# A change to a kernel

A Trainium2 kernel in raw Bass. Each change is traced through the code before it is run; then its result is given, and at the end why.

## The inputs

The reference program's inputs, by name, type and shape:

~~~text
L0_attn_x: float32 [2, 1024, 128]
L0_attn_w_cq: float32 [128, 96]
L0_attn_g_qnorm: float32 [96]
L0_attn_w_dq_nope: float32 [96, 512]
L0_attn_w_dq_rope: float32 [96, 1024]
L0_attn_w_ckv: float32 [128, 32]
L0_attn_g_kvnorm: float32 [32]
L0_attn_w_dk_nope: float32 [32, 512]
L0_attn_w_dv: float32 [32, 512]
L0_attn_w_krope: float32 [128, 64]
L0_attn_w_imp: float32 [128, 1]
L0_attn_w_selk: float32 [128, 1536]
L0_attn_w_selv: float32 [128, 512]
L0_attn_w_wink: float32 [128, 1536]
L0_attn_w_winv: float32 [128, 512]
L0_attn_w_gate: float32 [128, 3]
L0_attn_w_proj: float32 [512, 128]
L0_ffn_wqkv: float32 [2, 128, 1536]
L0_ffn_q_scale: float32 [2, 64]
L0_ffn_k_scale: float32 [2, 64]
L0_ffn_wo: float32 [2, 512, 128]
L0_ffn_ln_g: float32 [2, 128]
L0_ffn_ln_b: float32 [2, 128]
L0_ffn_w1: float32 [2, 128, 682]
L0_ffn_b1: float32 [2, 682]
L0_ffn_w2: float32 [2, 341, 128]
L0_ffn_b2: float32 [2, 128]
~~~

## The kernel

This version passes the check below. Parts that the changes do not touch are left out, as marked.

~~~python
from contextlib import ExitStack
import numpy as np
import concourse.bass as bass
from concourse import mybir
from concourse.alu_op_type import AluOpType as ALU
F32 = mybir.dt.float32
F32R = mybir.dt.float32r
BF16 = mybir.dt.bfloat16
ACT = mybir.ActivationFunctionType
AX = mybir.AxisListType
P = 128
B, T, C = 2, 1024, 128
NT = B * T // P
TB = T // P
H = 16
HEADS = H
NOPE, ROPE, VD = 32, 64, 32
QK = NOPE + ROPE
HALF = ROPE // 2
KEEP = 32
QL, KVL = 96, 32
NBR = 3
BANK = 512
NEG = -1.0e30
DEPTH, FH, FD, WIN = 2, 8, 64, 64
# ... lines 26 to 42 left out
def wait_apart(eng, S, sem, value):
    wait_past(eng, sem, value)
    eng.sem_inc(S(f"passed_{eng.engine.name}"), 1)
def prepare(nc, ins, K, ps, S):
    with ExitStack() as ctx:
        def sb(name, shape, dt=F32):
            return ctx.enter_context(nc.sbuf_tensor(name, shape, dt))
# ... lines 50 to 64 left out
        cosn = sb("cosn", [P, TB, HALF])
        sinn = sb("sinn", [P, TB, HALF])
        iota = sb("iota", [P, KEEP])
        onehot3 = sb("onehot3", [99, 3])
# ... lines 69 to 71 left out
        srec = sb("srec", [P, 2, NT])
        sqj = sb("sqj", [P, QL])
        zq = sb("zq", [P, NT, QL])
        zk = sb("zk", [P, NT, ROPE + KVL])
        ra = sb("ra", [P, TB, HALF])
        rb = sb("rb", [P, TB, HALF])
        sc = sb("sc", [33, T])
# ... lines 79 to 82 left out
        one1 = sb("one1", [33, 1])
# ... lines 84 to 91 left out
        block = ctx.enter_context(nc.Block())
        res, yT, nqT, kcT = K["res"], K["yT"], K["nqT"], K["kcT"]
# ... lines 94 to 109 left out
        def _(sp):
            for c in range(4):
                sp.dma_start(res[:, 4 * c:4 * c + 4, :], x_v[:, 4 * c:4 * c + 4, :]).then_inc(S(f"x_loaded{c}"), 16)
            for dst, src in consts:
                sp.dma_start(dst, src).then_inc(S("consts_loaded"), 16)
        ALLC = 16 * len(consts)
        @block.vector
        def _(dve):
            for t in range(NT):
                if t % 4 == 0:
                    dve.wait_ge(S(f"x_loaded{t // 4}"), 16)
                dve.bn_stats(stats[:, t, :], res[:, t, :]).then_inc(S("ln_stats"), 1)
# ... lines 122 to 125 left out
            dve.tensor_scalar(rstd[:], mv[:, :, 1], 1e-5, None, ALU.add).then_inc(S("ln_var"), 1)
            dve.wait_ge(S("ln_std"), 1)
            dve.reciprocal(rstd[:], std[:]).then_inc(S("ln_rstd"), 1)
            dve.wait_ge(S("ln_rstd"), 1)
            for t in range(NT):
# ... lines 131 to 141 stand in the diff
                dve.tensor_copy(z[:, t, :], ps[:, 4 + t % 2, 0:QL + KVL + ROPE]).then_inc(S("lat_copied"), 1)
            for b in range(B):
                dve.wait_ge(S("yT"), 2 * b + 2)
                dve.tensor_reduce(ysum[:, b:b + 1], yT[:, T * b:T * (b + 1)], AX.X, ALU.add).then_inc(S("ysum"), 1)
            for b in range(B):
                for c in range(2):
                    i = 2 * b + c
                    dve.wait_ge(S("imp_full"), i + 1)
                    if i == 0:
                        dve.wait_ge(S("sc_zero"), 1)
                    dve.tensor_copy(sc[32 * b:32 * b + 1, BANK * c:BANK * (c + 1)],
                                    ps[32 * b:32 * b + 1, 6 + c, :]).then_inc(S("imp_copied"), 1)
            dve.wait_ge(S("squares"), 2 * NT)
            dve.tensor_scalar(sroot[:, 0, :], ssq[:, 0, :], 1.0 / QL, 1e-6, ALU.mult, ALU.add).then_inc(S("msq"), 1)
            dve.tensor_scalar(sroot[:, 1, :], ssq[:, 1, :], 1.0 / KVL, 1e-6, ALU.mult, ALU.add).then_inc(S("msq"), 1)
            dve.wait_ge(S("rms"), 1)
            dve.reciprocal(srec[:], sroot[:]).then_inc(S("rrms"), 1)
            dve.wait_ge(S("rrms"), 1)
            dve.wait_ge(S("lat_copied"), NT)
            dve.tensor_tensor(zq[:], z[:, :, 0:QL], srec[:, 0, :].unsqueeze(2).to_broadcast([P, NT, QL]),
# ... lines 162 to 182 stand in the diff
                if r:
                    dve.wait_ge(S("top_round"), r)
                dve.max(top[:, r, :], cur).then_inc(S("top_found"), 1)
                dve.wait_ge(S("top_found"), r + 1)
                dve.match_replace(scw[:, r % 2, :], top[:, r, :], cur, -3.0e38).then_inc(S("top_round"), 1)
                cur = scw[:, r % 2, :]
# ... lines 189 to 195 stand in the diff
            dve.tensor_tensor(selm[:], rank[:], selm[:], ALU.mult).then_inc(S("rank1"), 1)
            dve.wait_ge(S("rank1"), 1)
            dve.tensor_scalar(rank[:], selm[:], -1.0, None, ALU.add).then_inc(S("rank2"), 1)
            dve.wait_ge(S("rankn_full"), 1)
            for b in range(B):
                tt = slice(TB * b, TB * (b + 1))
                dve.tensor_copy(rkn[:, tt], ps[:, 6 - 2 * b, tt]).then_inc(S("rankn"), 1)
# ... lines 203 to 206 left out
            dve.tensor_copy(K["selT"][:], ps[:, 7, 0:B * KEEP]).then_inc(S("selT"), 1)
            dve.wait_ge(S("gate_full"), 1)
            dve.tensor_scalar(gl[:], ps[0:96, 5, 0:B * 3].rearrange("p (b g) -> p b g", b=B), 1.0 / T, None,
                              ALU.mult).then_inc(S("gl"), 1)
# ... lines 211 to 213 left out
            dve.tensor_tensor(ge[:], gl[:], gm[:].unsqueeze(2).to_broadcast([96, B, 3]), ALU.subtract).then_inc(S("gd"), 1)
            dve.wait_ge(S("gexp"), 1)
            dve.tensor_reduce(gs[:], gl[:], AX.X, ALU.add).then_inc(S("gs"), 1)
# ... lines 217 to 219 left out
            for n, g in enumerate((0, 2, 1)):
                rows = slice(32 * n, 32 * n + 32)
                dve.tensor_tensor(K["gcol"][rows, :], gl[rows, :, g], gr[rows, :], ALU.mult).then_inc(S("gcol"), 1)
            for i in range(4):
                b, c = i // 2, i % 2
                cols = slice(BANK * c, BANK * (c + 1))
# ... lines 226 to 235 stand in the diff
            act.activation(std[:], rstd[:], ACT.Sqrt).then_inc(S("ln_std"), 1)
            for g in range(4):
                act.wait_ge(S("yT_full"), g + 1)
                act.activation(yT[:, BANK * g:BANK * (g + 1)], ps[:, g, :], ACT.Copy).then_inc(S("yT"), 1)
            for t in range(NT):
                act.wait_ge(S("lat_copied"), t + 1)
                for n, (o, w) in enumerate(((0, QL), (QL, KVL))):
                    if 2 * t + n:
                        act.wait_ge(S("squares"), 2 * t + n)
                    act.activation(sqj[:, 0:w], z[:, t, o:o + w], ACT.Square,
                                   accum_out=ssq[:, n, t:t + 1]).then_inc(S("squares"), 1)
            act.wait_ge(S("wdvT_full"), 1)
            act.activation(wdvT[:].rearrange("p g d -> p (g d)"), ps[:, 0, 0:H // 4 * KVL], ACT.Copy).then_inc(S("wdvT"), 1)
            for r in range(4):
                act.wait_ge(S("wvo_full"), r + 1)
                act.activation(K["wvo"][:, :, r, :], ps[0:KVL, r, :].rearrange("p (g c) -> p g c", c=C), ACT.Copy,
                               scale=gkv0[:]).then_inc(S("wvo"), 1)
            act.wait_ge(S("msq"), 2)
            act.activation(sroot[:], sroot[:], ACT.Sqrt).then_inc(S("rms"), 1)
            act.wait_ge(S("gqs"), 1)
            for g in range(4):
                act.wait_ge(S("nq_full"), g + 1)
                act.activation(nqT[:, BANK * g:BANK * (g + 1)], ps[0:QL, g, :], ACT.Copy, scale=gqs[:]).then_inc(S("nqT"), 1)
            for i in range(4):
                b, c = i // 2, i % 2
                act.wait_ge(S("kc_full"), i + 1)
                act.activation(kcT[64:96, BANK * i:BANK * (i + 1)], ps[64:96, i, :], ACT.Copy, scale=gkv[64:96, :]).then_inc(S("kcT"), 1)
                act.activation(K["kH1"][b][0:ROPE, BANK * c:BANK * (c + 1)], ps[0:ROPE, i, :], ACT.Copy).then_inc(S("krH"), 1)
            act.wait_ge(S("gd"), 1)
            act.activation(gl[:], ge[:], ACT.Exp).then_inc(S("gexp"), 1)
        @block.tensor
        def _(pe):
            ident = K["ident"]
            pe.wait_ge(S("consts_loaded"), ALLC)
# ... lines 270 to 274 left out
            for t in range(NT):
                if t % 4 == 0:
                    pe.wait_ge(S("yT"), t // 4 + 1)
                if t >= 2:
                    pe.wait_ge(S("lat_copied"), t - 1)
# ... lines 280 to 297 left out
            pe.wait_ge(S("lat_copied"), NT)
# ... lines 299 to 308 left out
            pe.wait_ge(S("zk"), 1)
            pe.wait_ge(S("kr_rot"), 2 * B)
# ... lines 311 to 317 left out
            pe.wait_ge(S("one1"), 1)
# ... lines 319 to 329 left out
class Ring:
    def __init__(self, first, loop, last):
        self.head = [len(first[k::RING]) for k in range(RING)]
        self.per = [len(loop[k::RING]) for k in range(RING)]
        self.place = {"first": {n: i for i, n in enumerate(first)}, "loop": {n: i for i, n in enumerate(loop)},
                      "last": {n: i for i, n in enumerate(last)}}
    def at(self, kind, slot, item):
        i = self.place[kind][item]
        k = i % RING
        return k, (i // RING if kind == "first" else self.head[k] + self.per[k] * slot + i // RING)
# ... lines 340 to 345 stand in the diff
    return pairs + [((a,), j, c) for a in (0, 1) for j in range(TB) for c in range(1 + (j >= 4))
                    if ((0, 1), j, c) not in pairs]
def timeline():
    mx = [("mx", *x) for x in score_tiles()]
    S = [("S", i) for i in range(TB)]
    W = [("W", i) for i in range(TB)]
    steps = [("q",), S[0], ("k",), ("qh",), S[1], ("n",), W[0], ("kh",), ("v",), S[2], W[1], ("a2s",), ("k2",)]
    steps += mx[0:4] + [("a2o",), S[3], W[2]] + mx[4:8] + [S[4], W[3]] + mx[8:12] + [S[5], W[4]]
    steps += mx[12:15] + [S[6], W[5]] + mx[15:17] + [S[7], W[6], ("mx2",)] + mx[17:19] + [W[7], ("invert",)]
    steps += mx[19:] + [("mt",), ("norm",), ("wp",)]
    return steps
def is_coming(step):
    return step[0] in COMING or step[0] in ("mx", "mx2")
# ... lines 359 to 372 left out
def latent_attention(nc, ins, K, ps, S, before, later):
    steps = timeline()
    first = [s for s in steps if is_coming(s)]
    last = [s for s in steps if not is_coming(s)]
    ring = Ring(items_of(first), items_of(steps), items_of(last))
    which = {"first": first, "loop": steps, "last": last}
    with ExitStack() as ctx:
        def sb(name, shape, dt=F32):
            return ctx.enter_context(nc.sbuf_tensor(name, shape, dt))
# ... lines 382 to 409 left out
        cN, wvo = K["cN"], K["wvo"].rearrange("p g r c -> p (g r) c")
        res, yT, nqT, kcT, ones = K["res"], K["yT"], K["nqT"], K["kcT"], K["ones"]
        cosT, sinT, ident, selT = K["cosT"], K["sinT"], K["ident"], K["selT"]
# ... lines 413 to 415 left out
        block = ctx.enter_context(nc.Block())
# ... lines 417 to 431 left out
        NLOAD = 16 * 9
# ... lines 433 to 444 left out
        def _(sp):
            for name in ("weighted", "out_read"):
                sp.sem_inc(S(name), CREDIT)
            before.clear(sp)
            for dst, src in head_loads(0):
                sp.dma_start(dst, src).then_inc(S("head_loaded"), 16)
            for dst, src in output_weights(0):
                sp.dma_start(dst, src).then_inc(S("wp_loaded"), 16)
            for dst, src in later:
                sp.dma_start(dst, src).then_inc(S("later_loaded"), 16)
            def slot(kind, s, h, b):
                u, ub = s + 1, 1 - b
                if kind != "first" and b == 1 and kind != "last":
                    sp.wait_ge(S("wpg_done"), 2 * h + 2)
                    for dst, src in output_weights(h + 1):
                        sp.dma_start(dst, src).then_inc(S("wp_loaded"), 16)
                if kind == "loop" and b == 0 and not (isinstance(h, int) and h == HEADS - 1):
                    k, n = ring.at(kind, s, ("k2",))
                    sp.wait_ge(full[k], n + 1)
                    for dst, src in head_loads(h + 1):
                        sp.dma_start(dst, src).then_inc(S("head_loaded"), 16)
                if kind != "last":
                    k, n = ring.at(kind, s, ("mt",))
                    sp.wait_ge(free[k], n + 1)
                    for n in range(NBR):
                        sp.dma_start(qH[ub][96 + n:97 + n, :].bitcast(F32).rearrange("a (j p) -> a j p", p=P),
                                     mT[TB * n:TB * (n + 1), :].bitcast(F32)).then_inc(S(f"maxrows{ub}"), 16)
            run_slots(sp, slot)
            if later:
                sp.wait_ge(S("later_loaded"), 16 * len(later))
        @block.tensor
        def _(pe):
            def slot(kind, s, h, b):
                u, ub = s + 1, 1 - b
                hu = h + 1 if b == 1 else h
# ... lines 480 to 493 left out
                def weighted(i):
                    k, n = ring.at(kind, s, ("S", 1, i, 1))
                    pe.wait_ge(free[k], n + 1)
                    pe.wait_ge(S("probs"), 2 * (TB * s + i + 1))
                    if i == 0:
                        pe.wait_ge(S("out_read"), CREDIT + s)
                    for c, lo, hi in pieces(i):
                        stop = (i == TB - 1) or (i == 3 and hi == BANK)
                        for g, (a, lhsT) in enumerate(((0, cN[:, TB * b + i, :]), (1, V[b][:, i, :]),
                                                       (0, ones[:]), (1, ones[:]))):
                            mm = pe.matmul(out_ps[32 * g:32 * g + 32, lo:hi], lhsT, pr[a][i % NPR][:, lo:hi],
                                           start=(i == 0), stop=stop)
# ... lines 506 to 513 stand in the diff
                                      start=True, stop=True).then_inc(full[k], 1)
                    elif op == "k":
                        for c in range(2):
                            k = take((op, c))
                            pe.matmul(bank(k)[0:QK, :], wk[:], yT[:, T * ub + BANK * c:T * ub + BANK * (c + 1)],
# ... lines 519 to 532 left out
                    elif op == "k2":
# ... lines 534 to 536 left out
                        pe.matmul(bank(k)[0:KEEP, 64:64 + VD], sel, wvs[:], start=True, stop=True).then_inc(full[k], 1)
                    elif op == "mx":
                        _, branches, j, c = step
# ... lines 540 to 560 left out
                    elif op == "mt":
                        k = take(step)
                        pe.wait_ge(S("mneg"), u + 1)
                        pe.transpose(bank(k)[0:NBR * TB, 0:P], mneg[:].rearrange("p a j -> p (a j)"), ident[:]).then_inc(full[k], 1)
# ... lines 565 to 601 left out
        def _(act):
# ... lines 603 to 667 left out
        def _(pool):
            def slot(kind, s, h, b):
                u, ub = s + 1, 1 - b
                for step in which[kind]:
                    op = step[0]
                    if op in ("qh", "kh"):
                        o, f, t, hi, lo = ("q", qf, qt, qH[ub], qL_[ub]) if op == "qh" else ("k", kf, kt, kH[1][ub], kL[1][ub])
                        pool.wait_ge(S(f"{o}terms"), 4 * (u + 1))
                        for c in range(2):
                            k, n = ring.at(kind, s, (o, c))
                            pool.wait_ge(free[k], n + 1)
                        pool.tensor_tensor(f[0:ROPE, :], f[0:ROPE, :], t[:], ALU.add).then_inc(S(f"{o}rot"), 1)
                        pool.wait_ge(S("qH_done" if op == "qh" else "kHw_done"), 2 * (u + 1))
                        pool.tensor_tensor(lo[:], f[:], hi[0:QK, :].bitcast(F32), ALU.subtract).then_inc(
                            S("qL_done" if op == "qh" else "kLw_done"), 1)
                    elif op == "S":
                        i = step[1]
                        for a in range(2):
                            k, n = ring.at(kind, s, ("S", a, i, pieces(i)[0][0]))
                            wait_apart(pool, S, free[k], n + 1)
                            d = pr[a][i % NPR][:, P * i:P * (i + 1)]
                            pool.affine_select(out=d, in_=d, pattern=[[1, P]], compare_op=ALU.is_ge, fill=0.0, base=0,
                                               channel_multiplier=-1).then_inc(S("probs"), 1)
                    elif op == "a2o":
                        wait_apart(pool, S, S("wp_loaded"), 48 * (h + 1))
                        pool.tensor_scalar(wpg[b][:], wp[:], K["gcol"][:, b:b + 1], None, ALU.mult).then_inc(S("wpg_done"), 1)
            run_slots(pool, slot)
        @block.vector
        def _(dve):
            def slot(kind, s, h, b):
# ... lines 698 to 702 left out
                for step in which[kind]:
                    op = step[0]
                    if op in ("q", "k"):
                        f, t = (qf, qt) if op == "q" else (kf, kt)
                        wait_past(dve, S("qL_done" if op == "q" else "kLw_done"), u)
                        for c in range(2):
# ... lines 709 to 713 left out
                            dve.tensor_tensor(t[HALF:ROPE, cols], bank(k)[0:HALF, :], sinT[0:HALF, cols], ALU.mult).then_inc(free[k], 1)
                    elif op == "n":
                        for c in range(2):
# ... lines 717 to 719 left out
                            dve.tensor_tensor(kL[0][ub][64:96, cols], bank(k)[64:96, :], kH[0][ub][64:96, cols].bitcast(F32),
                                              ALU.subtract).then_inc(free[k], 1)
                    elif op == "k2":
# ... lines 723 to 725 left out
                        dve.tensor_tensor(k2f[0:ROPE, :], kk[0:ROPE, :], cosT[:, 0:KEEP], ALU.mult).then_inc(x, 1)
                        dve.tensor_tensor(k2t[0:HALF, :], kk[HALF:ROPE, :], sinT[HALF:ROPE, 0:KEEP], ALU.mult).then_inc(x, 1)
                        dve.tensor_tensor(k2t[HALF:ROPE, :], kk[0:HALF, :], sinT[0:HALF, 0:KEEP], ALU.mult).then_inc(x, 1)
                        dve.tensor_copy(k2f[64:96, :], kk[64:96, :]).then_inc(x, 1)
                        dve.tensor_copy(V2[ub][:, 0:VD], bank(k)[0:KEEP, 64:64 + VD]).then_inc(x, 1)
                        dve.wait_ge(x, 6 * u + 5)
                        dve.tensor_tensor(k2f[0:ROPE, :], k2f[0:ROPE, :], k2t[:], ALU.add).then_inc(free[k], 1)
# ... lines 733 to 735 left out
                        dve.tensor_tensor(kL[2][ub][:], k2f[:], kH[2][ub][0:QK, :].bitcast(F32), ALU.subtract).then_inc(S("k2_done"), 1)
                    elif op == "mx":
                        _, branches, j, c = step
# ... lines 739 to 753 left out
                    elif op == "a2o":
                        for c in range(2):
# ... lines 756 to 758 left out
                            dve.tensor_tensor(tO[b][64:96, cols], bank(k)[64:96, :], rD[64:96, cols], ALU.mult).then_inc(free[k], 1)
                    elif op == "norm":
                        dve.wait_ge(S("rD01"), s + 1)
                        dve.tensor_tensor(tO[b][0:64, :], out_ps[0:64, :], rD[0:64, :], ALU.mult).then_inc(S("out_read"), 1)
                    elif op == "wp":
                        for c in range(2):
                            k = filled((op, c))
                            rows = res[:, TB * b + 4 * c:TB * b + 4 * (c + 1), :].rearrange("p t c -> p (t c)")
                            dve.tensor_tensor(rows, bank(k), rows, ALU.add).then_inc(free[k], 1)
# ... lines 768 to 772 left out
    for kind, steps in steps_of_kind.items():
# ... lines 774 to 779 left out
    def at(kind, slot, step, nth=0):
# ... lines 781 to 783 left out
def ffn_weights(ins, F):
# ... lines 785 to 789 left out
    for l in range(DEPTH):
        loads.append((F["lg"][:, l:l + 1], ins["L0_ffn_ln_g"][l].rearrange("(p a) -> p a", a=1)))
        loads.append((F["lb"][:, l:l + 1], ins["L0_ffn_ln_b"][l].rearrange("(p a) -> p a", a=1)))
        loads.append((F["b2"][:, l, :], ins["L0_ffn_b2"][l:l + 1, :].to_broadcast([P, C])))
        for c, (o, w) in enumerate(HCH):
            loads.append((F["w2"][0:w, l, c, :], ins["L0_ffn_w2"][l, o:o + w, :]))
            for half in range(2):
                loads.append((F["b1"][0:w, l, 3 * half + c:3 * half + c + 1],
                              ins["L0_ffn_b1"][l, HID * half + o:HID * half + o + w].rearrange("(p a) -> p a", a=1)))
    return loads
def ffn_begin(nc, ins, F, ps, S, before):
# ... lines 801 to 814 stand in the diff
            for n, name in ((0, "L0_ffn_q_scale"), (2, "L0_ffn_k_scale")):
                row = ins[name][l:l + 1, :]
                loads.append((gains[:, l, n, :], row.to_broadcast([P, FD])))
                loads.append((gains[:, l, n + 1, 0:HALF], row[:, HALF:FD].to_broadcast([P, HALF])))
                loads.append((gains[:, l, n + 1, HALF:FD], row[:, 0:HALF].to_broadcast([P, HALF])))
        block = ctx.enter_context(nc.Block())
        @block.sync
        def _(sp):
            before.clear(sp)
            for dst, src in loads:
                sp.dma_start(dst, src).then_inc(S("tables_loaded"), 16)
        @block.gpsimd
        def _(pool):
            pool.memset(F["minus_half"][:], -0.5).then_inc(S("zeroed"), 1)
            pool.memset(F["kT"][3][:], 0.0).then_inc(S("zeroed"), 1)
            pool.memset(F["vN"][3][:], 0.0).then_inc(S("zeroed"), 1)
# ... lines 831 to 841 stand in the diff
            act.activation(sd[:], va[:], ACT.Sqrt).then_inc(S("f_std"), 1)
        @block.vector
        def _(dve):
            for t in range(NT):
                dve.bn_stats(stats[:, t, :], res[:, t, :]).then_inc(S("f_stats"), 1)
            for t in range(NT):
                dve.wait_ge(S("f_stats"), t + 1)
                dve.bn_aggr(mv[:, t, :], stats[:, t, :]).then_inc(S("f_aggr"), 1)
            dve.wait_ge(S("f_aggr"), NT)
            dve.tensor_scalar(va[:], mv[:, :, 1], 1e-5, None, ALU.add).then_inc(S("f_var"), 1)
            dve.wait_ge(S("f_std"), 1)
            dve.reciprocal(rs[:], sd[:]).then_inc(S("f_rstd"), 1)
            dve.wait_ge(S("f_rstd"), 1)
            for t in range(NT):
# ... lines 856 to 865 stand in the diff
def window_attention(nc, F, ps, l, S):
    steps = window_order()
    kinds = {"first": [s for s in steps if s[0] == "a"], "loop": steps, "last": [s for s in steps if s[0] == "b"]}
    at = bank_uses(kinds, {"ah": (0,), "bw": (0,), "bx": (0,), "aq0": (1,), "aq1": (2,), "aq2": (3,), "at0": (1,),
                           "at1": (2,), "bs0": (4, 5), "bs1": (4, 5), "bt0": (6,), "bt1": (7,), "bt2": (6,), "bt3": (7,),
                           "bv0": (3,)})
    with ExitStack() as ctx:
        def sb(name, shape, dt=F32):
            return ctx.enter_context(nc.sbuf_tensor(f"{name}_l{l}", shape, dt))
        xa = sb("xa", [P, C])
# ... lines 876 to 891 left out
        xf, tabs, flags, ident, shift, edge = (F[k] for k in ("xf", "tabs", "flags", "ident", "shift", "edge"))
        near, starts = F["near"], F["starts"]
        kT, vN, sm, wqkv, wo = F["kT"], F["vN"], F["sm"], F["wqkv"], F["wo"]
        block = ctx.enter_context(nc.Block())
# ... lines 896 to 907 left out
        def prev(kind, t, step, nth=0):
# ... lines 909 to 911 left out
        def _(sp):
            for k in range(8):
                sp.sem_inc(free[k], CREDIT)
        @block.tensor
        def _(pe):
# ... lines 917 to 997 left out
        def _(act):
# ... lines 999 to 1035 left out
        def _(pool):
            def slot(kind, t, r):
                for step in kinds[kind]:
                    if step == "as":
                        pool.wait_ge(S("clipped"), t + 1)
                        pool.tensor_tensor(rn[:], ss[:], F["minus_half"][:], ALU.pow).then_inc(S("rn"), 1)
                    elif step in ("ar0", "ar1"):
                        n = int(step[2])
                        pool.wait_ge(S("cos_terms"), 2 * t + n + 1)
                        k, m = prev(kind, t, f"aq{n}")
                        pool.wait_ge(free[k], CREDIT + m + 1)
                        pool.tensor_tensor(qk[n][:], qk[n][:], qs[n][:], ALU.add).then_inc(S("rotated"), 1)
            run_slots(pool, slot)
        @block.vector
        def _(dve):
            def slot(kind, t, r):
# ... lines 1052 to 1056 left out
                for step in kinds[kind]:
                    if step == "ax":
                        dve.tensor_copy(xa[:], xf[:, t + 1, :]).then_inc(S("x_copied"), 1)
                        dve.tensor_scalar(xb[:], xf[:, t, FD:C], flags[:, bass.ds(t, 1)], None, ALU.mult).then_inc(S("x_copied"), 1)
                    elif step == "as":
                        dve.wait_ge(S("squares"), 2 * (t + 1))
                        dve.tensor_reduce(ss[:], sq[:].rearrange("p a (h d) -> p (a h) d", h=FH), AX.X, ALU.add).then_inc(S("sums"), 1)
                        dve.wait_ge(S("sums"), t + 1)
                        dve.tensor_scalar(ss[:], ss[:], 1e-24, None, ALU.max).then_inc(S("clipped"), 1)
                    elif step in ("ar0", "ar1"):
# ... lines 1067 to 1069 left out
                        dve.tensor_tensor(heads(qk[n][:]), heads(ps[:, k, :]),
                                          tabs[:, l, 2 * n, bass.ds(t, 1), :].to_broadcast([P, FH, FD]), ALU.mult).then_inc(S("cos_terms"), 1)
                        for o in range(2):
# ... lines 1073 to 1075 left out
                            dve.tensor_tensor(dst, src, tab, ALU.mult).then_inc(free[k] if o else S("sin_terms"), 1)
                    elif step in ("an0", "an1"):
# ... lines 1078 to 1080 left out
                        dve.tensor_tensor(heads(qk[n][:]), heads(qk[n][:]),
                                          rn[:, FH * n:FH * (n + 1)].unsqueeze(2).to_broadcast([P, FH, FD]),
                                          ALU.mult).then_inc(S("qk_scaled"), 1)
                    elif step in ("bs0", "bs1"):
                        gr = int(step[2])
                        if gr == 0:
                            dve.tensor_scalar(band[:, 0:WIN], near[:, 0:WIN], starts[:, bass.ds(g, 1)], None,
                                              ALU.add).then_inc(S("band"), 1)
# ... lines 1089 to 1093 left out
                        for o, k in enumerate((k4, k5)):
                            for e in range(2):
                                hh = 4 * gr + 2 * e + o
                                dve.tensor_tensor_reduce(sm[:, hh, 64:256], ps[:, k, 192 * e:192 * e + 192], band[:], 1.0,
                                                         -3.0e38, ALU.add, ALU.max, mx[:, hh:hh + 1]).then_inc(free[k] if e else S("maxed"), 1)
# ... lines 1099 to 1102 left out
                        dve.tensor_scalar(ng[:, 4 * gr:4 * gr + 4], mx[:, 4 * gr:4 * gr + 4], -1.0, None, ALU.mult).then_inc(S("neg_max"), 1)
# ... lines 1104 to 1106 left out
                    elif step == "bo":
                        dve.wait_ge(S("probs"), FH * (g + 1))
# ... lines 1109 to 1111 left out
                        dve.tensor_tensor(heads(oN[:]), heads(ps[:, k, :]), rr[:].unsqueeze(2).to_broadcast([P, FH, FD]),
                                          ALU.mult).then_inc(S("oN"), 1)
                        dve.wait_ge(S("oN"), g + 1)
                        dve.sem_inc(free[k], 1)
                    elif step == "bx":
                        k = filled(step)
                        dve.tensor_tensor(xf[:, t, :], ps[:, k, 0:P], xf[:, t, :], ALU.add).then_inc(free[k], 1)
            dve.tensor_copy(band[:], near[:]).then_inc(S("band"), 1)
            run_slots(dve, slot)
def gated_mlp(nc, F, ps, l, S, out_ap=None):
    NC4, W = NT // 4, BANK
    with ExitStack() as ctx:
        def sb(name, shape, dt=F32):
            return ctx.enter_context(nc.sbuf_tensor(f"{name}_m{l}", shape, dt))
        xp = sb("xp", [P, NT, FD])
        hn = sb("hn", [P, NT, C])
# ... lines 1128 to 1130 left out
        sd = sb("sd", [P, NT])
        rs = sb("rs", [P, NT])
        hT = sb("hTm", [P, NT * P])
        gg = sb("gg", [P, 3, W])
# ... lines 1135 to 1142 stand in the diff
                s = slice(4 * m, 4 * m + 4)
                dve.tensor_tensor(xp[:, s, :], xf[:, s, FD:C], flags[:, s].unsqueeze(2).to_broadcast([P, 4, FD]),
                                  ALU.mult).then_inc(S("xp"), 1)
            for m in range(NC4):
                s = slice(4 * m, 4 * m + 4)
                dve.tensor_copy(hn[:, s, 0:FD], xf[:, 4 * m + 1:4 * m + 5, 0:FD]).then_inc(S("lower"), 1)
                dve.wait_ge(S("shifted"), m + 1)
                dve.tensor_copy(hn[:, s, FD:C], ps[:, m, 0:4 * FD].rearrange("p (t d) -> p t d", t=4)).then_inc(S("upper"), 1)
# ... lines 1151 to 1158 left out
            dve.tensor_scalar(va[:], mv[:, :, 1], 1e-5, None, ALU.add).then_inc(S("var"), 1)
# ... lines 1160 to 1162 left out
            for t in range(NT):
                dve.tensor_scalar(hn[:, t, :], hn[:, t, :], mv[:, t, 0:1], rs[:, t:t + 1], ALU.subtract, ALU.mult).then_inc(S("normed"), 1)
            for m in range(NC4):
                s = slice(4 * m + 1, 4 * m + 5)
                dve.tensor_tensor(xf[:, s, :], xf[:, s, :], b2[:, l:l + 1, :].to_broadcast([P, 4, C]), ALU.add).then_inc(S("biased"), 1)
            if last:
                for m in range(NC4):
                    s = slice(4 * m + 1, 4 * m + 5)
                    dve.wait_ge(S("biased"), m + 1)
                    dve.tensor_tensor(xf[:, s, :], xf[:, s, :], res[:, 4 * m:4 * m + 4, :], ALU.add).then_inc(S("biased"), 1)
            dve.wait_ge(S("biased"), NC4 * (1 + last))
            with dve.Fori(0, NC4) as m:
                for c, (o, w) in enumerate(HCH):
                    dve.wait_ge(S("a_filled"), 3 * m + c + 1)
                    dve.wait_ge(S("gelu"), CREDIT + 3 * m + c + 1)
                    dve.scalar_tensor_tensor(out=hid[0:w, c, :], in0=ps[0:w, 3 + c, :], scalar=b1[0:w, l, c:c + 1],
                                             in1=gg[0:w, c, :], op0=ALU.add, op1=ALU.mult).then_inc(S("hidden"), 1)
                dve.wait_ge(S("out_filled"), m + 1)
                rows = xf[:, bass.ds(4 * m + 1, 4), :]
                dve.tensor_tensor(rows, ps[:, 7, :].rearrange("p (t c) -> p t c", t=4), rows, ALU.add).then_inc(S("out_done"), 1)
        @block.scalar
        def _(act):
            act.wait_ge(S("var"), 1)
            act.activation(sd[:], va[:], ACT.Sqrt).then_inc(S("std"), 1)
            for g in range(NC4):
                act.wait_ge(S("turned"), g + 1)
                act.activation(hT[:, W * g:W * (g + 1)], ps[:, g, :], ACT.Identity, scale=lg[:, l:l + 1],
                               bias=lb[:, l:l + 1]).then_inc(S("hT"), 1)
            with act.Fori(0, NC4) as m:
                act.wait_ge(S("hidden"), CREDIT + 3 * m)
                for c, (o, w) in enumerate(HCH):
                    act.wait_ge(S("g_filled"), 3 * m + c + 1)
                    act.activation(gg[0:w, c, :], ps[0:w, c, :], ACT.Gelu, bias=b1[0:w, l, 3 + c:4 + c]).then_inc(S("gelu"), 1)
        @block.tensor
        def _(pe):
            for m in range(NC4):
                pe.wait_ge(S("xp"), m + 1)
                o = ps[:, m, 0:4 * FD].rearrange("p (t d) -> p t d", t=4)
                pe.matmul(o, shift[:], xf[:, 4 * m + 1:4 * m + 5, FD:C], start=True, stop=False)
                pe.matmul(o, edge[:], xp[:, 4 * m:4 * m + 4, :], start=False, stop=True).then_inc(S("shifted"), 1)
            pe.wait_ge(S("upper"), NC4)
            for t in range(NT):
                pe.wait_ge(S("normed"), t + 1)
                mm = pe.transpose(ps[:, t // 4, P * (t % 4):P * (t % 4 + 1)], hn[:, t, :], ident[:])
                if t % 4 == 3:
                    mm.then_inc(S("turned"), 1)
            pe.wait_ge(S("hT"), NC4)
            with pe.Fori(0, NC4) as m:
                h = hT[:, bass.ds(W * m, W)]
                pe.wait_ge(S("gelu"), CREDIT + 3 * m)
                for c, (o, w) in enumerate(HCH):
                    pe.matmul(ps[0:w, c, :], w1[:, l, HID + o:HID + o + w], h, start=True, stop=True).then_inc(S("g_filled"), 1)
                pe.wait_ge(S("hidden"), CREDIT + 3 * m)
                for c, (o, w) in enumerate(HCH):
                    pe.matmul(ps[0:w, 3 + c, :], w1[:, l, o:o + w], h, start=True, stop=True).then_inc(S("a_filled"), 1)
                pe.wait_ge(S("out_done"), CREDIT + m)
                pe.wait_ge(S("hidden"), CREDIT + 3 * m + 3)
                for t in range(4):
                    for c, (o, w) in enumerate(HCH):
                        mm = pe.matmul(ps[:, 7, P * t:P * (t + 1)], hid[0:w, c, P * t:P * (t + 1)], w2[0:w, l, c, :],
                                       start=(c == 0), stop=(c == 2))
                mm.then_inc(S("out_filled"), 1)
        @block.sync
        def _(sp):
            for name in ("hidden", "gelu", "out_done"):
                sp.sem_inc(S(name), CREDIT)
            if last:
                o_v = out_ap.rearrange("b (t p) c -> p (b t) c", p=P)
                for m in range(NC4):
                    sp.wait_ge(S("out_done"), CREDIT + m + 1)
                    sp.dma_start(o_v[:, 4 * m:4 * m + 4, :], xf[:, 4 * m + 1:4 * m + 5, :]).then_inc(S("stored"), 16)
                sp.wait_ge(S("stored"), 16 * NC4)
def build(nc, ins, out):
    with ExitStack() as ctx:
        def sb(name, shape, dt=F32):
            return ctx.enter_context(nc.sbuf_tensor(name, shape, dt))
        ps = ctx.enter_context(nc.psum_tensor("ps", [P, 8, BANK], F32))
        res = sb("res", [P, NT, C])
        ident = sb("ident", [P, P])
        F = dict(res=res, ident=ident, shift=sb("shift", [P, P]), edge=sb("edge", [P, P]), near=sb("near", [P, P + WIN]),
# ... lines 1243 to 1247 left out
        with ExitStack() as actx:
            def sba(name, shape, dt=F32):
                return actx.enter_context(nc.sbuf_tensor(name, shape, dt))
            K = dict(res=res, ident=ident, identb=sba("identb", [P, P], BF16), maskb=sba("maskb", [P, P], BF16),
                     maskf=sba("maskf", [P, P]), cosT=sba("cosT", [ROPE, T]), sinT=sba("sinT", [ROPE, T]),
                     yT=sba("yT", [P, B * T]), nqT=sba("nqT", [QL, B * T]), kcT=sba("kcT", [96, B * T]),
                     ones=sba("ones", [P, VD]), cN=sba("cN", [P, NT, KVL]), wvo=sba("wvo", [KVL, H // 4, 4, C]), selT=sba("selT", [P, B * KEEP]), gcol=sba("gcol", [96, B]),
                     kH1=[sba(f"kH1{b}", [99, T], F32R) for b in range(B)],
                     kL1=[sba(f"kL1{b}", [QK, T], F32R) for b in range(B)],
                     kHw=[sba(f"kHw{b}", [99, T], F32R) for b in range(B)],
                     kH2=[sba(f"kH2{b}", [99, KEEP], F32R) for b in range(B)])
            with ExitStack() as pctx:
                SP_ = Sems(nc, pctx, "prep_")
                prepare(nc, ins, K, ps, SP_)
                latent_attention(nc, ins, K, ps, SA, SP_, ffn_weights(ins, F))
# ... lines 1263 to 1269 stand in the diff
                ffn_begin(nc, ins, F, ps, Sems(nc, bctx, "start_"), SA)
            SW, SM = Sems(nc, fctx, "win_"), Sems(nc, fctx, "mlp_")
            for l in range(DEPTH):
                window_attention(nc, F, ps, l, SW)
                gated_mlp(nc, F, ps, l, SM, out)
                if l < DEPTH - 1:
                    with nc.Block() as between:
                        @between.sync
                        def _(sp):
                            SW.clear(sp)
                            SM.clear(sp)
def _constants():
    f32 = np.float32
    f = (f32(1.0) / f32(10000.0) ** (np.arange(0, ROPE, 2, dtype=f32) / f32(ROPE))).astype(f32)
    a = np.outer(np.arange(T, dtype=f32), f).astype(f32)
    cos, sin = np.cos(a).astype(f32), np.sin(a).astype(f32)
    i, j = np.arange(P)[:, None], np.arange(P)[None, :]
    out = {
        "c_ident": np.eye(P, dtype=f32),
# ... lines 1289 to 1295 stand in the diff
    inv = (f32(1.0) / f32(10000.0) ** (half / f32(FD))).astype(f32)
    ang = (np.arange(T, dtype=f32)[:, None] * inv[None, :]).astype(f32)
    base = ((half + f32(0.4 * FD)) / f32(1.4 * FD)).astype(f32)
    power = ((np.arange(T, dtype=f32) - T // 2) / f32(WIN // 2)).astype(f32)
    scale = (base[None, :] ** power[:, None]).astype(f32)
    both = lambda a: np.concatenate([a, a], 1)
    sgn = np.concatenate([-np.ones(FD // 2, f32), np.ones(FD // 2, f32)])[None, :]
    out["c_qcos"] = both(np.cos(ang) * scale * f32(8.0)).astype(f32)
    out["c_qsin"] = (both(np.sin(ang) * scale * f32(8.0)) * sgn).astype(f32)
# ... lines 1305 to 1335 left out
~~~

## The check

Each version is built for the chip and then run in the instruction-level simulator with its race detector on. The run must end, and the outputs must be finite and agree with the reference within bounds. A version can fail by a data race, a semaphore race, a deadlock, NaN or inf, wrong values, a read of memory that it has not written, or a refusal by the build. The simulator fills memory that was never written with NaN and refuses most reads of bytes that still belong to an earlier tile.

## Change 1, to the kernel above

~~~diff
--- before.py
+++ after.py
@@ -131,11 +131,6 @@
                 dve.tensor_scalar(y[:, t, :], res[:, t, :], mv[:, t, 0:1], rstd[:, t:t + 1],
                                   ALU.subtract, ALU.mult).then_inc(S("y_ready"), 1)
             dve.wait_ge(S("consts_loaded"), ALLC)
-            dve.tensor_copy(K["identb"][:], K["ident"][:]).then_inc(S("misc_const"), 1)
-            dve.tensor_copy(K["maskb"][:], K["maskf"][:]).then_inc(S("misc_const"), 1)
-            dve.memset(K["ones"][:], 1.0).then_inc(S("misc_const"), 1)
-            dve.memset(sc[:], 0.0).then_inc(S("sc_zero"), 1)
-            dve.memset(one1[:], 1.0).then_inc(S("one1"), 1)
             dve.tensor_scalar(gqs[:], gq[:], float(QK) ** -0.5, None, ALU.mult).then_inc(S("gqs"), 1)
             for t in range(NT):
                 dve.wait_ge(S("lat_full"), t + 1)
@@ -162,21 +157,6 @@
                               ALU.mult).then_inc(S("zq"), 1)
             dve.tensor_tensor(zk[:, :, ROPE:], z[:, :, QL:QL + KVL],
                               srec[:, 1, :].unsqueeze(2).to_broadcast([P, NT, KVL]), ALU.mult).then_inc(S("zk"), 1)
-            dve.tensor_tensor(K["cN"][:], z[:, :, QL:QL + KVL],
-                              srec[:, 1, :].unsqueeze(2).to_broadcast([P, NT, KVL]), ALU.mult).then_inc(S("cN"), 1)
-            kr = QL + KVL
-            n = 0
-            for b in range(B):
-                tt = slice(TB * b, TB * (b + 1))
-                x1, x2 = z[:, tt, kr:kr + HALF], z[:, tt, kr + HALF:kr + ROPE]
-                for o, (u, v, op) in enumerate([(x1, x2, ALU.subtract), (x2, x1, ALU.add)]):
-                    if n:
-                        dve.wait_ge(S("kr_rot"), n)
-                    dve.scalar_tensor_tensor(out=ra[:], in0=u, scalar=1.0 / H, in1=cosn[:], op0=ALU.mult, op1=ALU.mult).then_inc(S("kr_terms"), 1)
-                    dve.scalar_tensor_tensor(out=rb[:], in0=v, scalar=1.0 / H, in1=sinn[:], op0=ALU.mult, op1=ALU.mult).then_inc(S("kr_terms"), 1)
-                    n += 1
-                    dve.wait_ge(S("kr_terms"), 2 * n)
-                    dve.tensor_tensor(zk[:, tt, HALF * o:HALF * (o + 1)], ra[:], rb[:], op).then_inc(S("kr_rot"), 1)
             dve.wait_ge(S("imp_copied"), 4)
             cur = sc[:]
             for r in range(4):
@@ -189,7 +169,7 @@
             dve.wait_ge(S("top_round"), 4)
             dve.tensor_tensor(selm[:], cur, sc[:], ALU.not_equal).then_inc(S("selm"), 1)
             dve.wait_ge(S("selm"), 1)
-            dve.wait_ge(S("misc_const"), 3)
+            dve.wait_ge(S("misc_const"), 1)
             dve.tensor_tensor_scan(rank[:], K["ones"][0:33, 0:1].to_broadcast([33, T]), selm[:], 0.0,
                                    ALU.mult, ALU.add).then_inc(S("rank0"), 1)
             dve.wait_ge(S("rank0"), 1)
@@ -226,10 +206,38 @@
                 dve.wait_ge(S("krH"), i + 1)
                 dve.tensor_tensor(K["kL1"][b][0:ROPE, cols], ps[0:ROPE, i, :], K["kH1"][b][0:ROPE, cols].bitcast(F32),
                                   ALU.subtract).then_inc(S("krL"), 1)
+        @block.gpsimd
+        def _(pool):
+            pool.memset(sc[:], 0.0).then_inc(S("sc_zero"), 1)
+            pool.memset(one1[:], 1.0).then_inc(S("one1"), 1)
+            pool.memset(K["ones"][:], 1.0).then_inc(S("misc_const"), 1)
+            pool.wait_ge(S("consts_loaded"), ALLC)
+            pool.tensor_copy(K["identb"][:], K["ident"][:]).then_inc(S("misc_const"), 1)
+            pool.tensor_copy(K["maskb"][:], K["maskf"][:]).then_inc(S("misc_const"), 1)
+            pool.wait_ge(S("misc_const"), 3)
+            for n, (b, m, k) in enumerate((b, m, k) for b in range(B) for m, k in enumerate(("kH1", "kHw", "kH2"))):
+                w = KEEP if k == "kH2" else T
+                if n:
+                    pool.wait_ge(S("aug"), n)
+                pool.tensor_copy(K[k][b][96:99, :], onehot3[96:99, m:m + 1].to_broadcast([3, w])).then_inc(S("aug"), 1)
+            pool.wait_ge(S("aug"), NBR * B)
+            pool.wait_ge(S("lat_copied"), NT)
+            pool.wait_ge(S("rrms"), 1)
+            pool.tensor_tensor(K["cN"][:], z[:, :, QL:QL + KVL],
+                              srec[:, 1, :].unsqueeze(2).to_broadcast([P, NT, KVL]), ALU.mult).then_inc(S("cN"), 1)
+            kr = QL + KVL
+            n = 0
             for b in range(B):
-                for n, k in enumerate(("kH1", "kHw", "kH2")):
-                    w = KEEP if k == "kH2" else T
-                    dve.tensor_copy(K[k][b][96:99, :], onehot3[96:99, n:n + 1].to_broadcast([3, w])).then_inc(S("aug"), 1)
+                tt = slice(TB * b, TB * (b + 1))
+                x1, x2 = z[:, tt, kr:kr + HALF], z[:, tt, kr + HALF:kr + ROPE]
+                for o, (u, v, op) in enumerate([(x1, x2, ALU.subtract), (x2, x1, ALU.add)]):
+                    if n:
+                        pool.wait_ge(S("kr_rot"), n)
+                    pool.tensor_tensor(ra[:], u, cosn[:], ALU.mult).then_inc(S("kr_terms"), 1)
+                    pool.tensor_tensor(rb[:], v, sinn[:], ALU.mult).then_inc(S("kr_terms"), 1)
+                    n += 1
+                    pool.wait_ge(S("kr_terms"), 2 * n)
+                    pool.tensor_tensor(zk[:, tt, HALF * o:HALF * (o + 1)], ra[:], rb[:], op).then_inc(S("kr_rot"), 1)
         @block.scalar
         def _(act):
             act.wait_ge(S("ln_var"), 1)
@@ -340,6 +348,7 @@
 RING = 6
 NPR = 3
 CREDIT = 1
+PROJECTIONS = {"q", "k", "n", "v", "k2"}
 COMING = {"q", "qh", "k", "kh", "n", "v", "k2", "mt"}
 def score_tiles():
     pairs = [((0, 1), 4 * c + j, c) for c in range(2) for j in range(2)]
@@ -506,8 +515,9 @@
                     mm.then_inc(S("weighted"), 1)
                 for step in which[kind]:
                     op = step[0]
+                    if step == next(x for x in steps if x[0] in PROJECTIONS):
+                        pe.wait_ge(S("head_loaded"), NLOAD * (hu + 1))
                     if op == "q":
-                        pe.wait_ge(S("head_loaded"), NLOAD * (hu + 1))
                         for c in range(2):
                             k = take((op, c))
                             pe.matmul(bank(k)[0:QK, :], wq[:], nqT[:, T * ub + BANK * c:T * ub + BANK * (c + 1)],
@@ -801,14 +811,13 @@
     with ExitStack() as ctx:
         def sb(name, shape, dt=F32):
             return ctx.enter_context(nc.sbuf_tensor(name, shape, dt))
-        raw = sb("raw_tables", [P, 4, TB, FD])
-        gains = sb("gains", [P, DEPTH, 4, FD])
+        raw, gains = F["raw"], F["gains"]
         stats = sb("f_stats", [P, NT, 6])
         mv = sb("f_mv", [P, NT, 2])
         va = sb("f_va", [P, NT])
         sd = sb("f_sd", [P, NT])
         rs = sb("f_rs", [P, NT])
-        res, xf, tabs = F["res"], F["xf"], F["tabs"]
+        res, xf = F["res"], F["xf"]
         loads = [(raw[:, n], ins[name].rearrange("(t p) d -> p t d", p=P))
                  for n, name in enumerate(("c_qcos", "c_qsin", "c_kcos", "c_ksin"))]
         for l in range(DEPTH):
@@ -831,11 +840,7 @@
             pool.memset(F["sm"][:], 0.0).then_inc(S("zeroed"), 1)
             pool.memset(xf[:, 0, :], 0.0).then_inc(S("zeroed"), 1)
             pool.wait_ge(S("tables_loaded"), 16 * len(loads))
-            for l in (1,):
-                for n in range(4):
-                    for b in range(B):
-                        pool.tensor_tensor(tabs[:, l, n, TB * b:TB * (b + 1), :], raw[:, n],
-                                           gains[:, l, n:n + 1, :].to_broadcast([P, TB, FD]), ALU.mult).then_inc(S("tabs"), 1)
+            rotation_tables(pool, F, 0, (2, 3), S("tabs"))
         @block.scalar
         def _(act):
             act.wait_ge(S("f_var"), 1)
@@ -856,10 +861,12 @@
                 dve.tensor_scalar(xf[:, t + 1, :], res[:, t, :], mv[:, t, 0:1], rs[:, t:t + 1],
                                   ALU.subtract, ALU.mult).then_inc(S("xf"), 1)
             dve.wait_ge(S("tables_loaded"), 16 * len(loads))
-            for n in range(4):
-                for b in range(B):
-                    dve.tensor_tensor(tabs[:, 0, n, TB * b:TB * (b + 1), :], raw[:, n],
-                                      gains[:, 0, n:n + 1, :].to_broadcast([P, TB, FD]), ALU.mult).then_inc(S("tabs"), 1)
+            rotation_tables(dve, F, 0, (0, 1), S("tabs"))
+def rotation_tables(eng, F, l, which, signals):
+    for n in which:
+        for b in range(B):
+            eng.tensor_tensor(F["tabs"][:, l, n, TB * b:TB * (b + 1), :], F["raw"][:, n],
+                              F["gains"][:, l, n:n + 1, :].to_broadcast([P, TB, FD]), ALU.mult).then_inc(signals, 1)
 def window_order():
     return ["ax", "ah", "bs0", "aq0", "aq1", "aq2", "bs1", "as", "ar0", "ar1", "bt0", "bt1", "bv0", "an0", "an1", "bt2", "bv1",
             "bt3", "bv2", "bv3", "bo", "at0", "at1", "bw", "bx"]
@@ -1135,8 +1142,12 @@
         hid = sb("hid", [P, 3, W])
         xf, res, flags, ident, shift, edge = (F[k] for k in ("xf", "res", "flags", "ident", "shift", "edge"))
         w1, w2, b1, b2, lg, lb = (F[k] for k in ("w1", "w2", "b1", "b2", "lg", "lb"))
+        last = l == DEPTH - 1
         block = ctx.enter_context(nc.Block())
-        last = l == DEPTH - 1
+        if not last:
+            @block.gpsimd
+            def _(pool):
+                rotation_tables(pool, F, l + 1, range(4), S("tabs"))
         @block.vector
         def _(dve):
             for m in range(NC4):
@@ -1263,7 +1274,8 @@
         with ExitStack() as fctx:
             def sbf(name, shape, dt=F32):
                 return fctx.enter_context(nc.sbuf_tensor(name, shape, dt))
-            F.update(xf=sbf("xf", [P, NT + 1, C]), minus_half=sbf("minus_half", [P, 2 * FH]), tabs=sbf("tabs", [P, DEPTH, 4, NT, FD]),
+            F.update(xf=sbf("xf", [P, NT + 1, C]), minus_half=sbf("minus_half", [P, 2 * FH]), raw=sbf("raw", [P, 4, TB, FD]),
+                     gains=sbf("gains", [P, DEPTH, 4, FD]), tabs=sbf("tabs", [P, DEPTH, 4, NT, FD]),
                      sm=sbf("sm", [P, FH, 2 * P]), kT=[sbf(f"kT{n}", [P, 4, P]) for n in range(4)],
                      vN=[sbf(f"vN{n}", [P, INNER]) for n in range(4)])
             with ExitStack() as bctx:
@@ -1289,7 +1301,7 @@
         "c_causal": np.where(j > i, f32(NEG), f32(0.0)).astype(f32),
         "c_cosT": np.ascontiguousarray(np.concatenate([cos, cos], 1).T),
         "c_sinT": np.ascontiguousarray(np.concatenate([sin, -sin], 1).T),
-        "c_cosN": cos, "c_sinN": sin,
+        "c_cosN": cos / f32(H), "c_sinN": sin / f32(H),
         "c_iota": np.tile(np.arange(KEEP, dtype=f32), (P, 1)),
     }
     half = np.arange(0, FD, 2, dtype=f32)
~~~

### Trace

**Step 1. The hunks in order.**
- Prepare, vector: the identb, maskb, ones, sc and one1 writes leave the queue.
- Prepare, vector: the cN product and the kr rotation leave (z, srec, ra, rb, zk[:, :, 0:64]; semaphores cN, kr_terms, kr_rot).
- Prepare, vector: the wait on misc_const drops from 3 to 1.
- Prepare: a gpsimd program takes all of that, plus the aug copies into rows 96:99 of kH1, kHw and kH2.
- Latent, tensor: the head_loaded wait hangs on the first step found in PROJECTIONS.
- ffn_begin: raw and gains come from F, and layer-0 tables are split between gpsimd (n = 2, 3) and vector (n = 0, 1).
- gated_mlp: for l = 0 gpsimd writes layer-1 tables; `last` is set earlier.
- build: F gains raw and gains.
- Constants: c_cosN and c_sinN are divided by 16.

**Step 2. sc, one1 and ones, before first use.** Gpsimd issues three memsets before any wait, so no wait can hold them up. The first vector write into sc is the imp copy at i = 0, behind `dve.wait_ge(S("sc_zero"), 1)`. Trips i = 1..3 follow that wait on the same queue. The full read `cur = sc[:]` stands behind imp_copied 4. one1 is guarded by `pe.wait_ge(S("one1"), 1)`; its reader is in left-out lines, and the threshold matches the single increment.

**Step 3. Can misc_const 1 mean something other than ones?** The three increments all sit on gpsimd in the order ones, identb, maskb. The wait of 1 precedes a scan that, of the three, reads only `K["ones"][0:33, 0:1]`. The Trainium skill's GPSIMD page says each core begins N+1 only after its own share of N, and that an instruction completes when all eight cores are done. Every core's share of ones therefore ends before its share of identb, so identb cannot complete first. Value 1 implies that ones has landed. identb and maskb are not read by this scan, and the latent block uses them only after prepare's block. Any wait on misc_const in left-out tensor lines is not visible.

**Step 4. consts on gpsimd.** identb reads ident, maskb reads maskf, aug reads onehot3[96:99]. All stand after `pool.wait_ge(S("consts_loaded"), ALLC)`, the full total. The list itself is left out, but vector formerly read the same tensors behind the same total.

**Step 5. aug by hand.** n runs 0..5 over b = 0, 1 and m = 0, 1, 2. Trip 0 writes kH1[0][96:99, 0:1024] from column 0. Trip 2 waits for aug 2 and writes kH2[0], width 32, column 2. Trip 5 waits for 5 and writes kH2[1]. The final wait is NBR*B = 6, equal to six increments. Does this race with scalar's `K["kH1"][b][0:ROPE, ...]`? That covers rows 0–63 and aug covers 96–98, so the bytes are disjoint. The F32R destination holds constants from a one-hot tensor; gpsimd already writes such tiles (`lo[:]` in latent), and all operands start at partition 96 in SBUF.

**Step 6. cN and the rotation.** Gpsimd waits for lat_copied 16 and rrms 1. lat_copied 16 means that the last z tile has been copied out of PSUM; rrms 1 means that srec has been written. No later printed write touches either. No PSUM operand reaches gpsimd.

Trip n = 0: ra = x1·cos, rb = x2·sin, kr_terms reaches 2, wait 2, zk columns 0:32, kr_rot 1. Next trip: wait kr_rot 1 before ra is overwritten, terms reach 4, columns 32:64. The last trip waits for kr_rot 3, then terms 8, and kr_rot ends at 4. Tensor waits for `kr_rot` 2*B = 4 and zk 1, so both halves of zk are complete. Vector writes columns 64:96 and gpsimd writes 0:64: no overlap.

**Step 7. The scale and its form.** scalar_tensor_tensor with 1/H became tensor_tensor with constants divided by `f32(H)` = 16, a power of two, so the products are unchanged apart from underflow. x1, cosn and ra are all [128, 8, 32]. The printed readers of cosn and sinn are only these; cosT and sinT are separate constants.

**Step 8. Could prepare close a cycle?** Gpsimd waits for rrms, which needs yT, imp_full, squares and rms. Of gpsimd's outputs, the printed chain needs only sc_zero, issued unconditionally first. Tensor's kr_rot wait needs gpsimd, which needs rrms. Is rrms behind tensor's kr_rot wait? rrms needs imp_full, and tensor's `one1` wait is printed after `pe.wait_ge(S("kr_rot"), 2 * B)`. The old vector order settles this: imp_copied trips and rrms preceded the rotation on the same queue, so if imp_full came after tensor's kr_rot wait the earlier version would have been stuck. Tensor's order is unchanged, so imp_full does not depend on kr_rot, and the one1 wait printed later serves something else. Gpsimd now gets rrms just as vector did.

**Step 9. Vector's removed waits.** Only kr_rot and kr_terms went. The next vector code has its own waits: imp_copied 4, top_round, selm. ra and rb are no longer used there.

**Step 10. head_loaded.** `steps` is timeline(), whose first member of PROJECTIONS is ("q",). It occurs in first and loop, not in last, so the wait precedes the same matmuls with the same value `NLOAD * (hu + 1)`.

**Step 11. Tables.** ffn_begin loads gains for every l in range(DEPTH), n = 0..3, and raw for four names. Both engines wait for tables_loaded in full. Vector covers n = 0, 1 and gpsimd 2, 3, each with b = 0, 1: eight disjoint slices of layer 0. Window 0 reads `tabs[:, l, 2 * n, ...]` with l = 0 only. In mlp 0 gpsimd writes all eight slices of layer 1; nothing else there touches tabs, and window 1 is a later block. Are raw and gains still alive? They moved into fctx, which spans the layer loop, so yes.

**Step 12. tabs in SM.** Eight increments with no wait, then `SM.clear(sp)` in the between block. Is that clear unordered? The mlp block ends first; out_done's final increment in layer 0 likewise has no waiter there before the same clear, so ordering rests on the block end for both. Layer 1 skips the gpsimd program, so nothing accumulates.

**Step 13. Space and names.** raw is 8192 bytes and gains 2048 per partition, now kept through window and mlp. The total cannot be formed. The visible large items (tabs 32768, xf 8704, sm, kT and several mlp tiles around 4–8 KiB each) leave that modest growth plausible against about 208 KiB. `last` is defined before its first use.

**Step 14. Weighing.** No printed line shows a fault. The riskiest new access is gpsimd's write of zk beside vector's, read by tensor; `pe.wait_ge(S("kr_rot"), 2 * B)` closes it. Second is the lowered misc_const threshold, closed by gpsimd's order with ones first. What remains open lies in left-out waits and in the exact space total. A pass is expected.

Verdict before the run: it passes the check (chance of passing: 84 in 100).

### Result

The version passed the check.

## Why change 1 passed

A near version failed with a data race:

~~~text
RaceCondition: Serialization hazard (Pool instruction with Q7 core 6 reading SBUF partitions 96-111 then Pool instruction with Q7 core 0 reading SBUF partitions 96-111): the earlier instruction is Pool instruction #9 and engine Pool is only synchronized with Pool instructions through #4 when the current instruction issues; two Q7 cores both reading, or both writing, the same 16 SBUF partitions at the same time can corrupt data and hang the Pool engine (seen on trn2 hardware). Make the Pool engine wait for the earlier instruction's completion before it issues the current one.
Earlier instruction:
[cut]
~~~

From that version to this one:

~~~diff
--- before.py
+++ after.py
@@ -215,8 +215,11 @@
             pool.tensor_copy(K["identb"][:], K["ident"][:]).then_inc(S("misc_const"), 1)
             pool.tensor_copy(K["maskb"][:], K["maskf"][:]).then_inc(S("misc_const"), 1)
-            for b in range(B):
-                for n, k in enumerate(("kH1", "kHw", "kH2")):
-                    w = KEEP if k == "kH2" else T
-                    pool.tensor_copy(K[k][b][96:99, :], onehot3[96:99, n:n + 1].to_broadcast([3, w])).then_inc(S("aug"), 1)
+            pool.wait_ge(S("misc_const"), 3)
+            for n, (b, m, k) in enumerate((b, m, k) for b in range(B) for m, k in enumerate(("kH1", "kHw", "kH2"))):
+                w = KEEP if k == "kH2" else T
+                if n:
+                    pool.wait_ge(S("aug"), n)
+                pool.tensor_copy(K[k][b][96:99, :], onehot3[96:99, m:m + 1].to_broadcast([3, w])).then_inc(S("aug"), 1)
+            pool.wait_ge(S("aug"), NBR * B)
             pool.wait_ge(S("lat_copied"), NT)
             pool.wait_ge(S("rrms"), 1)
@@ -346,4 +349,5 @@
 NPR = 3
 CREDIT = 1
+PROJECTIONS = {"q", "k", "n", "v", "k2"}
 COMING = {"q", "qh", "k", "kh", "n", "v", "k2", "mt"}
 def score_tiles():
@@ -512,6 +516,7 @@
                 for step in which[kind]:
                     op = step[0]
+                    if step == next(x for x in steps if x[0] in PROJECTIONS):
+                        pe.wait_ge(S("head_loaded"), NLOAD * (hu + 1))
                     if op == "q":
-                        pe.wait_ge(S("head_loaded"), NLOAD * (hu + 1))
                         for c in range(2):
                             k = take((op, c))
~~~

The place that could most easily have broken is the run of small copies that the change puts on gpsimd: `pool.tensor_copy(K[k][b][96:99, :], ...)`. These operands start at partition 96. The instructions around them (`identb`, `maskb`, the `cN` product) start at partition 0. The message's two core numbers for the same partitions show that Q7 cores are counted from the operand's start: core 0 serves 96–111 in an aug copy, while core 6 serves 96–111 in a full-height instruction. Two cores reading the same 16 partitions at once can corrupt data and hang the engine.

In the near version no wait for the earlier instruction's completion separated the kinds. The message has Pool instruction #9 unsynchronized, with core 6 reading 96–111, then core 0 reading 96–111. The named pair's text is cut; the likely pair is the `maskb` or `identb` copy followed by an aug copy.

In this version `pool.wait_ge(S("misc_const"), 3)` holds the first aug copy until `ones`, `identb` and `maskb` have completed. `pool.wait_ge(S("aug"), n)` spaces the copies, and `pool.wait_ge(S("aug"), NBR * B)`, value 6, finishes them before `cN` goes back to start 0. In the kernel before the change these copies ran on vector, which has no Q7 cores.

The trace in hindsight. The deciding hazard was missed. Step 5 recounted the aug waits correctly (none before trip 0, then 1 to 5, then 6) but examined only byte overlap with scalar's rows, the F32R destination and start legality; it never asked which core serves partitions 96–111, so the purpose of the misc_const 3 and aug 6 waits went unseen. Step 14 then named zk as the riskiest access. Step 3 used the per-core order soundly for operands that all start at partition 0.

Step 8 argued from the old vector order, with tensor's imp lines left out; steps 2 and 4 rested on left-out readers and the consts list. The pass settles the space doubt of step 13, and in the simulator the cycle doubt of step 8; the chip was not run.

To carry over. When work moves to the Pool engine, compare start partitions of neighbouring Pool instructions: where they differ, different Q7 cores can serve the same 16 partitions, so check that a wait on the earlier instruction's completion stands between them.
